# A change to a kernel

A Trainium2 kernel in raw Bass for eight cores. Each change is traced through the code before it is run; then its result is given, and at the end why.

## The inputs

From the reference program:

~~~python
kernel_name = 'mk_seq_preln_d1_jaxref_r8_7c46b5'
~~~

The reference program's inputs, by name, type and shape, before any split over the cores:

~~~text
L0_attn_x: float32 [1, 2048, 128]
L0_attn_Wq: float32 [128, 128]
L0_attn_Wkv: float32 [256, 128]
L0_attn_Wo: float32 [128, 128]
L0_ffn_w_gate: float32 [352, 128]
L0_ffn_w_up: float32 [352, 128]
L0_ffn_w_down: float32 [128, 352]
~~~

## The kernel

This version passes the check below. Parts that the changes do not touch are left out, as marked.

~~~python
from contextlib import ExitStack
import concourse.bass as bass
from concourse import mybir
F32 = mybir.dt.float32
BF16 = mybir.dt.bfloat16
I32 = mybir.dt.int32
U32 = mybir.dt.uint32
ALU = mybir.AluOpType
ACT = mybir.ActivationFunctionType
AX_X = mybir.AxisListType.X
P = 128
CORES = 8
N, D = 2048, 128
HEADS, DH = 16, 8
PAIRS = HEADS // 2
INNER = 352
BLOCK = 16
LN_EPS = 1e-5
DEN_EPS = 1e-8
MASKED = -3.0e38
CHUNK = 512
TILES = CHUNK // P
CHUNKS = N // CHUNK
KEY_TILES = N // P
OWN = N // CORES
SEGS = OWN // P
SUB = P // CORES
SUBS = OWN // SUB
GROUP = 2 * SUB
STRIP = GROUP * CORES
GROUPS = P // GROUP
QUAD = 4
QUADS = HEADS // QUAD
PARTS_MAX = 4
Q_PARTS = (0, 0, 1, 1, 0, 2)
K_PARTS = (0, 1, 0, 1, 2, 0)
STACK = 2 * DH
MAX_ROW = STACK * len(Q_PARTS)
BANKS = 7
ACC_BANK = BANKS
P_RING = 12
HALF = INNER // 2
EXPONENT = 0x7F800000
ROUND_BASE = 1.5 * 2.0 ** 22
TIE_DOWN = 1.0 - 2.0 ** -22
W_ROWS = 88
W_TILES = 2 * INNER // W_ROWS
W_JOBS = W_TILES // 2
Q_STEPS = 9
WARM_UP = 40
WARM_STEP = 3
DOWN_ROWS = HALF // 2
DOWN_TILES = INNER // DOWN_ROWS
UNITS = [(s, g) for s in range(SEGS) for g in range(QUADS)]
SETUPS = ("q", *range(CHUNKS))
SPLIT_ON_VEC = ("q", 0, 1)
POOL_STEPS = (6, 7, 8)
POOL_SPREADS = (("q", 1), (0, 2), (0, 5), (1, 1), (2, 1), (2, 2))
DIRECT_UNITS = (0, 3)
def block_no(b):
    return SETUPS.index(b)
def block_tiles(b):
    return SEGS if b == "q" else TILES
def quant_engine(job, i):
    return "pool" if i in POOL_STEPS and not (job[0] in "xh" and job[1] == SEGS - 1) else "vec"
def spread_queue(b, r):
    return "pool" if (b, r) in POOL_SPREADS else "sync"
def score_banks(s):
    banks = []
    for r in range(GROUPS):
        keys = STRIP * (GROUPS * s + r + 1)
        for n in range(keys // CHUNK):
            banks.append([(r, n * CHUNK, CHUNK, (n + 1) * CHUNK == keys, n)])
    banks.append([(r, STRIP * (GROUPS * s + r), STRIP, True, PARTS_MAX - 1) for r in range(0, GROUPS, 2)])
    return sorted(banks, key=bank_chunk)
def bank_chunk(bank):
    return max((k0 + w - 1) // CHUNK for _, k0, w, _, _ in bank)
def prob_subs(s, kt):
    return range(max(s * SUBS // SEGS, kt), (s + 1) * SUBS // SEGS)
def prob_width(s, kt):
    return SUB * len(prob_subs(s, kt))
def key_tiles(s):
    return (s + 1) * KEY_TILES // SEGS
def on_diagonal(s, kt):
    return kt >= s * KEY_TILES // SEGS
ENGINES = ("pe", "act", "vec", "pool", "sp")
START = {"pe": 6.6, "act": 1.9, "vec": 2.4, "pool": 2.7, "sp": 0.6}
LATENCY = 0.2
SAME_ENGINE = 0.1
DMA_LATENCY = 1.7
DMA_US = 0.65
POOL_DMA_US = 1.05
LOAD_US = 0.73
QUANT_US = (0.33, 0.08, 0.12, 0.25, 0.16, 0.16, 0.25, 0.25, 0.25)
JOBS = [("w", r) for r in range(W_JOBS)] + [("wd", r) for r in range(2)]
JOBS += [(name, m, half) for name in "xh" for m in range(SEGS) for half in range(2)]
STAGES = {
    "load": (("sp", LOAD_US),), "load_w": (("sp", LOAD_US),), "load_wf": (("sp", 2 * LOAD_US),),
    "warm": (("pe", 0.165),), "qp_zero": (("pool", 1.85),), "ones": (("pool", 1.85),),
    "counts": (("pool", 0.25),), "ln_rstd": (("pool", 1.2),),
    "proj_v": (("pe", 0.87), ("act", 0.5)), "part_1": (("act", 0.52),), "part_2": (("act", 0.52),),
    "max": (("vec", 0.1), ("pool", 0.9)), "max_T": (("pe", 0.11), ("act", 0.2), ("sp", 2 * DMA_US)),
    "acc": (("act", 0.2),), "out_T": (("pe", 0.11), ("vec", 0.5)), "attn_T": (("pe", 0.11), ("act", 0.2)),
    "out_proj": (("pe", 0.22), ("vec", 0.2)), "f_stats": (("vec", 0.4),), "f_rstd": (("pool", 1.2),),
# ... lines 105 to 108 left out
SHARED_USERS = {"x_T", "proj", "proj_v", "max_T", "out_T", "attn_T", "out_proj", "f_T", "gate_up", "h_T", "down_0", "down",
                "w_T", "wd_T"}
NO_BANK = {"pv", "warm", "down"}
IN_ORDER = {"load", "ones", "counts", "ln_stats", "ln_rstd", "ln_norm", "proj", "rest_1", "part_2", "part_3", "max"}
BANK_SHARE = {"score": 2, "prob": 5}
def spreads(b, queue=None):
    which = Q_PARTS if b == "q" else K_PARTS
    return [(r, part) for r, part in enumerate(which) if queue in (None, spread_queue(b, r))]
def whole_in_bank(b):
    return b in SPLIT_ON_VEC[1:]
def stages(step):
    kind, *a = step
    if kind == "score":
        u, j = a
        bank = score_banks(UNITS[u][0])[j]
        return ("pe", 0.24 + 0.11 * sum(diag for *_, diag, _ in bank)), ("vec", 0.6)
    if kind in ("prob", "pv"):
        u, kt = a
        n = prob_width(UNITS[u][0], kt)
        if kind == "pv":
            return ("pe", 0.08 + n * 0.00155),
        return ("pe", 4 * n / 2400 + 0.03 * on_diagonal(UNITS[u][0], kt)), ("act", 0.06 + 4 * n / 1200)
    if kind == "quant":
        job, i = a
        by = quant_engine(job, i)
        width = {"x": 0.25, "h": 0.72, "w": 1.0, "wd": 0.72}[job[0]]
        return (by, (0.06 + QUANT_US[i] * width) * (1 if by == "vec" else 2.6)),
    if kind == "max_T" and a[0] in DIRECT_UNITS:
        return ("pe", 0.25), ("act", 0.48)
    if kind == "spread":
        return (("sp", DMA_US) if spread_queue(*a) == "sync" else ("pool", POOL_DMA_US)),
    if kind in ("ln_stats", "ln_norm"):
        return ("vec", 0.12 + 0.28 * block_tiles(a[0]) if kind == "ln_stats" else 0.26 * block_tiles(a[0])),
    if kind == "x_T":
        return ("pe", 0.11 * block_tiles(a[0])), ("act", 0.05 + 0.11 * block_tiles(a[0]))
    if kind == "proj":
        if a[0] == "q":
            return ("pe", 0.43), ("vec", 0.6)
        return ("pe", 0.86), ("act", 0.48 if whole_in_bank(a[0]) else 0.96)
    if kind in ("rest_1", "part_3"):
        return ("vec" if a[0] in SPLIT_ON_VEC else "pool", 0.6 if a[0] in SPLIT_ON_VEC else 1.25),
    return STAGES[kind]
def drained_by(step):
    if step[0] == "proj" and whole_in_bank(step[1]):
        return ("rest_1", step[1]), "vec"
    if step[0] in ("score", "out_T", "out_proj", "gate_up", "down") or step == ("proj", "q"):
        return step, "vec"
    return step, "act"
def needs(step, eng):
    kind, *a = step
    def after(*before, extra=0.0):
        return [(before, stages(before)[-1][0], extra)]
    if kind == "load_w":
        return after("load", 0)
    if kind == "load_wf":
        return after("load", 1)
    if kind == "ln_stats":
        return after("load", a[0], extra=DMA_LATENCY) + (after("ln_norm", SETUPS[block_no(a[0]) - 2])
                                                         if block_no(a[0]) >= 2 else [])
    if kind == "proj_v" and eng == "act":
# ... lines 169 to 173 left out
    if kind == "spread":
        b, r = a
        part = (Q_PARTS if b == "q" else K_PARTS)[r]
        first = ("part_1" if b == "q" else "proj", b)
        part_there = [(first, "act", 0.0)] if part == 0 else after(("part_2", "part_3")[part - 1], b)
        return part_there + (after("ones", b) if b != "q" else after("qp_zero"))
    if kind == "score" and eng == "pe":
        blocks = ["q", bank_chunk(score_banks(UNITS[a[0]][0])[a[1]])]
        return [need for b in blocks for r, _ in spreads(b) for need in after("spread", b, r, extra=DMA_LATENCY)]
    if kind == "max" and eng == "vec":
        return [need for j in range(len(score_banks(UNITS[a[0]][0]))) for need in after("score", a[0], j)]
    if kind == "prob":
        u, kt = a
        if eng == "pe":
            return after("max_T", u, extra=0.0 if u in DIRECT_UNITS else DMA_LATENCY)
        i = PROBS.index((u, kt))
        return after("pv", *PROBS[i - P_RING]) if i >= P_RING else []
    if kind == "pv":
        u, kt = a
# ... lines 193 to 223 left out
    if kind in chain and eng == stages(step)[0][0]:
        return after(chain[kind], *a)
    return []
WARM_STEPS = [(where, i) for where, count in (("start", 44), ("x", 26), ("h", 26)) for i in range(count)]
PROBS = [(u, kt) for u, (s, _) in enumerate(UNITS) for kt in range(key_tiles(s))]
def all_steps():
    steps = [(kind, b) for kind in ("load", "ln_stats", "ln_rstd", "ln_norm", "x_T", "proj", "rest_1", "part_2", "part_3")
             for b in SETUPS]
    steps += [(kind, c) for kind in ("ones", "counts", "proj_v") for c in range(CHUNKS)]
    steps += [("warm", *w) for w in WARM_STEPS]
    steps += [("qp_zero",), ("load_w",), ("load_wf",), ("part_1", "q"), ("w_T", 0), ("w_T", 1), ("wd_T",)]
    steps += [("spread", b, r) for part in range(3) for b in SETUPS for r, p in spreads(b) if p == part]
    steps += [("score", u, j) for u, (s, _) in enumerate(UNITS) for j in range(len(score_banks(s)))]
    steps += [(kind, *p) for kind in ("prob", "pv") for p in PROBS]
    steps += [(kind, u) for kind in ("max", "max_T", "acc", "out_T") for u in range(len(UNITS))]
    steps += [("quant", job, i) for job in JOBS for i in range(Q_STEPS)]
    steps += [(kind, m) for kind in ("attn_T", "out_proj", "f_stats", "f_rstd", "f_norm", "f_T", "down_0", "down")
              for m in range(SEGS)]
    return steps + [(kind, m, half) for kind in ("gate_up", "h_T") for m in range(SEGS) for half in range(2)]
URGENT = -100.0
URGENT_PATIENCE = 0.6
PATIENCE = {"pe": 0.13, "act": 0.58, "vec": 0.03, "pool": 0.19, "sp": 0.07}
RANK = {"score": -5.81, "max": -20.66, "ffn": 6.82, "weights": 41.99, "setup": (-4.3, -3.3, -4.0, -17.8, 3.3), "proj_v": 5.9,
        "ones": 42.09, "pv_lag": -0.43}
def rank(step):
# ... lines 249 to 252 left out
    if kind in ("max", "max_T"):
        return a[0] + RANK["max"]
    if kind in ("prob", "pv"):
        return a[0] + a[1] / key_tiles(UNITS[a[0]][0]) - (RANK["pv_lag"] if kind == "pv" else 0)
    if kind in ("acc", "out_T"):
# ... lines 258 to 263 left out
    if kind in ("w_T", "wd_T", "load_wf"):
# ... lines 265 to 267 left out
    if kind in ("attn_T", "out_proj", "f_stats", "f_rstd", "f_norm", "f_T", "gate_up", "h_T", "down_0", "down"):
        return RANK["ffn"] if a[0] < SEGS - 1 else URGENT
    if kind == "warm":
        return 1000.0
    if kind == "qp_zero":
        return RANK["setup"][0] + RANK["ones"]
    if kind == "load_w":
        return RANK["setup"][1]
    if kind in ("proj_v", "counts"):
        return RANK["setup"][block_no(a[0])] + RANK["proj_v"]
    if kind == "ones":
        return RANK["setup"][block_no(a[0])] + RANK["ones"]
    return RANK["setup"][block_no(a[0])]
def make_orders():
    steps = all_steps()
    tasks = [(step, eng) for step in steps for eng, _ in stages(step)]
    time_of = {(step, eng): us for step in steps for eng, us in stages(step)}
    before, followers = {}, {task: [] for task in tasks}
    for step in steps:
        engines = [eng for eng, _ in stages(step)]
        for i, eng in enumerate(engines):
# ... lines 289 to 293 left out
    for kind in IN_ORDER:
# ... lines 295 to 310 left out
    def release(task):
        ready = max([ends[t] + extra for t, extra in before[task]], default=0.0)
        open_tasks[task[1]].append((ready, task[0]))
# ... lines 314 to 318 left out
        for eng in ENGINES:
# ... lines 320 to 336 left out
        start, eng, step = best
# ... lines 338 to 365 left out
def bass_preln_attention_fp4_ffn(nc, x_keys, x_own, w_attn, w_gate_up, w_down, out):
    orders, bank_of, held_before = make_orders()
    def numbers(eng, *kinds):
        return {s: i for i, s in enumerate(s for s in orders[eng] if s[0] in kinds)}
# ... lines 370 to 375 left out
    for eng in ("vec", "pool"):
# ... lines 377 to 379 left out
    for eng in ("act", "vec"):
        drains = [users_by_drain[s, eng] for s in orders[eng] if (s, eng) in users_by_drain]
        drain_no.update({s: (eng, i + 1) for i, s in enumerate(drains)})
    with ExitStack() as ctx:
        def sb(name, shape, dt):
            return ctx.enter_context(nc.sbuf_tensor(name, shape, dt))
        def sem(name):
            return ctx.enter_context(nc.semaphore(name))
        QP = sb("QP", [P, PAIRS, SUBS, 2, SUB], BF16)
        KP = sb("KP", [P, PAIRS, N], BF16)
        V1 = sb("V1", [P, KEY_TILES, HEADS, DH + 1], F32)
        probs = sb("probs", [P, P_RING, CHUNK], F32)
        x_sb = sb("x_sb", [P, CHUNKS, TILES, D], F32)
        x_q = sb("x_q", [P, SEGS, D], F32)
        wa = sb("wa", [P, 4 * D + 1], F32)
        wgu_in = sb("wgu_in", [W_ROWS, W_TILES, D], F32)
        wd_in = sb("wd_in", [P, INNER], F32)
        wgu_T = sb("wgu_T", [P, 2 * INNER], F32)
        wd_T = sb("wd_T", [DOWN_ROWS, DOWN_TILES, P], F32)
# ... lines 399 to 413 left out
        parts = sb("parts", [P, blocks_n, 3, CHUNK], BF16)
# ... lines 415 to 439 left out
        ps = ctx.enter_context(nc.psum_tensor("ps", [P, 8, CHUNK], F32))
        wq, wk, wv, wo = (wa[:, i * D:(i + 1) * D] for i in range(4))
        valid = wa[:, 4 * D:4 * D + 1]
        x_loaded = [sem(f"x_loaded{c}") for c in range(CHUNKS)]
        xq_loaded = sem("xq_loaded")
        w_loaded, wf_loaded = sem("w_loaded"), sem("wf_loaded")
        consts_ready, idents_ready = sem("consts_ready"), sem("idents_ready")
        qp_cleared, maxima_cleared, acc_cleared = sem("qp_cleared"), sem("maxima_cleared"), sem("acc_cleared")
        scale_set, strip_rows_set = sem("scale_set"), sem("strip_rows_set")
        ones_ready = sem("ones_ready")
        v_counted = sem("v_counted")
        pool_chain = sem("pool_chain")
        stats_done, means_done = sem("stats_done"), sem("means_done")
        rstd_done, xn_done = sem("rstd_done"), sem("xn_done")
        shared_filled = sem("shared_filled")
# ... lines 455 to 458 left out
        qk_spread = {b: sem(f"qk_spread_{b}") for b in SETUPS}
# ... lines 460 to 471 left out
        def filled(step):
            return shared_no[step] + 1
        def wait_drained(eng, step):
            if step[0] == "score":
                eng.wait_ge(score_reduced, score_no[step] + 1)
            elif step[0] == "prob":
                eng.wait_ge(prob_done, prob_no[step] + 1)
            else:
                by, n = drain_no[step]
                eng.wait_ge(shared_drained[by], n)
        def wait_quant(eng, job, i=Q_STEPS - 1):
            by, n = step_done[job, i]
            eng.wait_ge(quant_done[by], n)
        def wait_spread(eng, b):
            eng.wait_ge(qk_spread[b], 16 * len(spreads(b, "sync")))
            if spreads(b, "pool"):
                eng.wait_ge(qk_spread_2[b], 16 * len(spreads(b, "pool")))
        def tiles_until(b):
            return sum(block_tiles(k) for k in SETUPS[:block_no(b) + 1])
        def blocks(ap):
            return ap.rearrange("p (b k) -> p b k", k=BLOCK)
# ... lines 493 to 505 left out
        def split_by(b):
            return "vec" if b in SPLIT_ON_VEC else "pool"
        def split_count(b):
            return sum(split_by(k) == split_by(b) for k in SETUPS[:block_no(b) + 1])
        def split(eng, unit, step):
            kind, b = step
            n, slot = block_no(b), block_no(b)
            if kind == "rest_1":
                eng.wait_ge(part1_done, n + 1)
                whole = qk_rest[:, slot]
                if whole_in_bank(b):
                    unit.tensor_tensor(qk_rest[:, slot], ps[:, bank_of["proj", b]], parts[:, slot, 0],
                                       ALU.subtract).then_inc(shared_drained["vec"], 1)
                else:
                    wait_drained(eng, ("proj", b))
                    unit.tensor_tensor(whole, whole, parts[:, slot, 0], ALU.subtract).then_inc(rest_done[split_by(b)], 1)
            else:
                eng.wait_ge(part2_done, n + 1)
                unit.tensor_tensor(parts[:, slot, 2], qk_rest[:, slot], parts[:, slot, 1],
                                   ALU.subtract).then_inc(part3_done[split_by(b)], 1)
        def wait_rest(eng, b):
            if whole_in_bank(b):
                wait_drained(eng, ("proj", b))
            else:
                same = [k for k in SETUPS if split_by(k) == split_by(b) and not whole_in_bank(k)]
                eng.wait_ge(rest_done[split_by(b)], same.index(b) + 1)
        def wait_part(eng, b, part):
            if b == "q":
                eng.wait_ge(qp_cleared, 1)
            else:
                eng.wait_ge(ones_ready, b + 1)
            if part < 2:
                eng.wait_ge((part1_done, part2_done)[part], block_no(b) + 1)
            else:
                eng.wait_ge(part3_done[split_by(b)], split_count(b))
            if b != "q" and part == 0:
                eng.wait_ge(ones_ready, b + 1)
        def spread_to(b):
            if b == "q":
                return QP[:].rearrange("p a j h i -> p a (j h i)"), Q_PARTS
            return KP[:, :, b * CHUNK:(b + 1) * CHUNK], K_PARTS
        def quantise(eng, unit, job, i):
            data, a, m, (amax, scale, inv), rows, nb = quant_views(job)
            def per_block(ap):
                return ap.unsqueeze(2).broadcast_to([rows, nb, BLOCK])
            if i > 0:
                wait_quant(eng, job, i - 1)
            else:
                if job[0] in ("w", "wd"):
                    eng.wait_ge(wf_loaded, 32)
                elif job[0] == "x":
                    eng.wait_ge(f_norm_done, job[1] + 1)
# ... lines 558 to 576 left out
            else:
                ins = unit.tensor_tensor(blocks(data), blocks(a), per_block(scale), ALU.mult)
            ins.then_inc(quant_done[step_done[job, i][0]], 1)
        key_view = x_keys.rearrange("(c t p) d -> c p t d", t=TILES, p=P)
        own_view = x_own.rearrange("(t p) d -> p t d", p=P)
        out_view = out.rearrange("(t p) d -> t p d", p=P)
        block = ctx.enter_context(nc.Block())
        @block.sync
        def _(sp):
            for step in orders["sp"]:
                kind, *a = step
                if kind == "load" and a[0] == "q":
                    sp.dma_start(x_q[:], own_view).then_inc(xq_loaded, 16)
                elif kind == "load":
                    c = a[0]
                    sp.dma_start(x_sb[:, c], key_view[c]).then_inc(x_loaded[c], 16)
                elif kind == "load_w":
                    sp.dma_start(wa[:], w_attn).then_inc(w_loaded, 16)
                elif kind == "load_wf":
                    sp.dma_start(wgu_in[:], w_gate_up.rearrange("(r p) k -> p r k", p=W_ROWS)).then_inc(wf_loaded, 16)
                    sp.dma_start(wd_in[:], w_down).then_inc(wf_loaded, 16)
                elif kind == "spread":
                    b, r = a
                    dst, which = spread_to(b)
                    wait_part(sp, b, which[r])
                    sp.dma_start(dst[STACK * r:STACK * (r + 1)], parts[:, block_no(b), which[r]]).then_inc(qk_spread[b], 16)
                elif kind == "max_T":
                    u = a[0]
                    s, g = UNITS[u]
                    wait_drained(sp, step)
                    subs = slice(s * SUBS // SEGS, (s + 1) * SUBS // SEGS)
                    half = P // 2
                    for k in range(2):
                        sp.dma_start(QP[MAX_ROW:MAX_ROW + 3, 2 * g + k, subs].rearrange("p j h i -> p (j h i)"),
                                     neg_row[:, u, k * half:(k + 1) * half]).then_inc(neg_spread[u], 16)
                elif kind == "down":
                    m = a[0]
                    wait_drained(sp, step)
                    sp.dma_start(out_view[m], y_sb[:, m]).then_inc(y_stored, 16)
            sp.wait_ge(y_stored, 16 * SEGS)
        @block.gpsimd
        def _(pool):
            chain = [0]
            def link(ins):
                chain[0] += 1
                ins.then_inc(pool_chain, 1)
                return chain[0]
# ... lines 624 to 630 left out
            pool.wait_ge(pool_chain, a)
            nc.gpsimd.tensor_copy(ident_b[:], ident[:]).then_inc(idents_ready, 1)
            pool.wait_ge(pool_chain, b)
            nc.gpsimd.affine_select(out=strip_mask[:], in_=strip_mask[:], compare_op=ALU.is_ge, fill=MASKED,
                                    base=CORES - 1, pattern=[[-1, STRIP]], channel_multiplier=CORES).then_inc(consts_ready, 1)
            pool.wait_ge(pool_chain, c)
            nc.gpsimd.affine_select(out=prob_mask[:], in_=prob_mask[:], compare_op=ALU.is_ge, fill=MASKED,
                                    base=CORES - 1, pattern=[[0, QUAD], [CORES, SUB]],
                                    channel_multiplier=-1).then_inc(consts_ready, 1)
            for step in orders["pool"]:
                kind, *a = step
                if kind == "ln_rstd":
# ... lines 643 to 646 left out
                    pool.wait_ge(pool_chain, n)
                    nc.gpsimd.tensor_tensor(rstd[:, k, 0:t], var_eps[:, k, 0:t], minus_half[:, 0:t],
                                            ALU.pow).then_inc(rstd_done, 1)
                elif kind == "qp_zero":
                    nc.gpsimd.memset(QP[:].rearrange("p a j h i -> p (a j h i)").bitcast(U32), 0).then_inc(qp_cleared, 1)
                elif kind == "ones":
                    c = a[0]
                    nc.gpsimd.memset(KP[:, :, c * CHUNK:(c + 1) * CHUNK].bitcast(U32),
                                     0x3F803F80).then_inc(ones_ready, 1)
                elif kind == "counts":
                    c = a[0]
                    counts = nc.gpsimd.memset(V1[:, c * TILES:(c + 1) * TILES, :, DH:DH + 1], 1.0)
                    if c > 0:
                        counts.then_inc(v_counted, 1)
                    else:
                        n = link(counts)
                        pool.wait_ge(pool_chain, n)
                        pool.wait_ge(w_loaded, 16)
                        nc.gpsimd.tensor_scalar(V1[:, 0, :, DH], V1[:, 0, :, DH], valid, None,
                                                ALU.mult).then_inc(v_counted, 1)
                elif kind == "spread":
                    b, r = a
                    dst, which = spread_to(b)
                    wait_part(pool, b, which[r])
                    pool.dma_start(dst[STACK * r:STACK * (r + 1)],
                                   parts[:, block_no(b), which[r]]).then_inc(qk_spread_2[b], 16)
                elif kind in ("rest_1", "part_3"):
                    split(pool, nc.gpsimd, step)
                elif kind == "quant":
                    quantise(pool, nc.gpsimd, *a)
                elif kind == "max":
# ... lines 678 to 685 left out
                    pool.wait_ge(pool_chain, n)
                    nc.gpsimd.tensor_tensor(third, neg_rest[:, u], second, ALU.subtract).then_inc(neg_parts_done, 1)
                elif kind == "f_rstd":
                    m = a[0]
# ... lines 690 to 695 left out
        def _(act):
            for step in orders["act"]:
                kind, *a = step
                if kind == "prob":
                    u, kt = a
                    i, n = prob_no[step], QUAD * prob_width(UNITS[u][0], kt)
                    act.wait_ge(prob_filled, i + 1)
# ... lines 703 to 712 left out
                elif kind == "part_1":
                    wait_drained(act, ("proj", "q"))
                    nc.scalar.copy(parts[:, 0, 0], qk_rest[:, 0]).then_inc(part1_done, 1)
                elif kind == "part_2":
                    b = a[0]
                    wait_rest(act, b)
                    nc.scalar.copy(parts[:, block_no(b), 1], qk_rest[:, block_no(b)]).then_inc(part2_done, 1)
                elif kind == "proj":
                    b = a[0]
                    n, slot = block_no(b), block_no(b)
                    bank = bank_of[step]
                    act.wait_ge(shared_filled, filled(step))
                    nc.scalar.copy(parts[:, slot, 0], ps[:, bank]).then_inc(part1_done, 1)
                    if not whole_in_bank(b):
                        nc.scalar.copy(qk_rest[:, slot], ps[:, bank]).then_inc(shared_drained["act"], 1)
# ... lines 728 to 733 left out
                elif kind in ("x_T", "proj_v", "max_T", "attn_T", "f_T", "h_T", "w_T", "wd_T"):
# ... lines 735 to 740 left out
                    elif kind == "proj_v":
# ... lines 742 to 744 left out
                        if c == 0:
                            act.wait_ge(w_loaded, 16)
                            nc.scalar.activation(V1[:, 0, :, 0:DH], heads[:, 0], ACT.Copy, scale=valid)
                            heads, first = heads[:, 1:], 1
                        last = nc.scalar.copy(V1[:, first:(c + 1) * TILES, :, 0:DH], heads)
                    elif kind == "max_T":
                        u = a[0]
                        s, g = UNITS[u]
                        if u in DIRECT_UNITS:
                            act.wait_ge(qp_cleared, 1)
                            first = s * SUBS // SEGS
                            for r in range(GROUPS):
                                last = nc.scalar.copy(QP[MAX_ROW:MAX_ROW + 3, 2 * g:2 * g + 2, first + 2 * r:first + 2 * r + 2],
                                                      ps[MAX_ROW:MAX_ROW + 3, bank, r * P:(r + 1) * P].rearrange(
                                                          "p (a f h i) -> p a f h i", a=2, f=2, h=2))
# ... lines 760 to 773 left out
        def _(vec):
            nc.vector.memset(ps[:, ACC_BANK, 0:P], 0.0).then_inc(acc_cleared, 1)
            half_rows = P // 2
            for head in range(2):
                for col in range(2):
                    nc.vector.memset(head_scale[head * half_rows:(head + 1) * half_rows, col:col + 1],
                                     DH ** -0.5 if head == col else 0.0).then_inc(scale_set, 1)
            nc.vector.memset(part_max[:], MASKED).then_inc(maxima_cleared, 1)
            vec.wait_ge(idents_ready, 1)
            for k in range(2):
                rows = ident[:, 0:GROUP].rearrange("p (f i) -> p f i", f=2).unsqueeze(2).broadcast_to([P, 2, 2, SUB])
                nc.vector.tensor_copy(strip_rows[:, k], rows).then_inc(strip_rows_set, 1)
            for step in orders["vec"]:
                kind, *a = step
                if kind == "score":
# ... lines 789 to 793 left out
                    if i == 0:
                        vec.wait_ge(maxima_cleared, 1)
                    filled_bank = ps[:, bank_of[step]]
                    if len(bank) == 1:
# ... lines 798 to 802 left out
                elif kind == "max":
                    u = a[0]
                    vec.wait_ge(score_reduced, last_score[u])
                    nc.vector.tensor_reduce(neg_max[:, u], part_max[:, u], AX_X, ALU.max, negate=True).then_inc(neg_max_done, 1)
                elif kind == "ln_stats":
                    b = a[0]
                    n, until = block_no(b), tiles_until(b)
                    if b == "q":
                        vec.wait_ge(xq_loaded, 16)
                    else:
                        vec.wait_ge(x_loaded[b], 16)
                    tokens = x_q if b == "q" else x_sb[:, b]
                    for t in range(block_tiles(b)):
                        nc.vector.bn_stats(stats[:, n, t], tokens[:, t]).then_inc(stats_done, 1)
                    vec.wait_ge(stats_done, until)
                    for t in range(block_tiles(b)):
                        nc.vector.bn_aggr(mean_var[:, n, t], stats[:, n, t]).then_inc(means_done, 1)
                elif kind == "ln_norm":
                    b = a[0]
# ... lines 822 to 839 left out
                elif kind == "out_T":
# ... lines 841 to 844 left out
                    heads = ps[:, bank, 0:P].rearrange("p (h r) -> p h r", h=QUAD)
                    nc.vector.tensor_scalar(den[:, u], heads[:, :, DH], DEN_EPS, None, ALU.add).then_inc(den_done, 1)
                    vec.wait_ge(den_done, u + 1)
                    nc.vector.reciprocal(rden[:, u], den[:, u]).then_inc(rden_done, 1)
                    vec.wait_ge(rden_done, u + 1)
                    nc.vector.tensor_tensor(
# ... lines 851 to 853 left out
                elif kind == "out_proj":
                    m = a[0]
                    bank = bank_of[step]
                    vec.wait_ge(shared_filled, filled(step))
                    nc.vector.tensor_tensor(x1[:, m], ps[:, bank, 0:D], x_q[:, m], ALU.add).then_inc(shared_drained["vec"], 1)
                elif kind == "f_stats":
                    m = a[0]
                    wait_drained(vec, ("out_proj", m))
                    nc.vector.bn_stats(f_stats[:, m], x1[:, m]).then_inc(f_stats_done, 1)
                    vec.wait_ge(f_stats_done, m + 1)
                    nc.vector.bn_aggr(f_mean_var[:, m], f_stats[:, m]).then_inc(f_means_done, 1)
                elif kind == "f_norm":
                    m = a[0]
# ... lines 867 to 882 left out
                elif kind == "down":
                    m = a[0]
                    bank = bank_of[step]
                    vec.wait_ge(shared_filled, filled(step))
                    nc.vector.tensor_tensor(y_sb[:, m], ps[:, bank, 0:D], x1[:, m], ALU.add).then_inc(shared_drained["vec"], 1)
        @block.tensor
        def _(pe):
            def take(step):
                if step in held_before:
                    wait_drained(pe, held_before[step])
                return bank_of[step]
            pe.wait_ge(idents_ready, 1)
            def idle(products):
                for _ in range(products):
                    pe.matmul(ps[:, ACC_BANK, P:2 * P], ident_b[:], ident_b[:], start=True, stop=True, skip_group_check=True)
            pe.wait_ge(acc_cleared, 1)
            idle(WARM_UP)
            chunks_seen = set()
            for step in orders["pe"]:
                kind, *a = step
                if kind == "score":
# ... lines 904 to 906 left out
                    banks = score_banks(s)[j]
                    if i == 0:
                        wait_spread(pe, "q")
                        pe.wait_ge(qp_cleared, 1)
                        pe.wait_ge(consts_ready, 2)
                        pe.wait_ge(strip_rows_set, 2)
                    for c in range(bank_chunk(banks) + 1):
                        if c not in chunks_seen:
                            chunks_seen.add(c)
                            wait_spread(pe, c)
                            pe.wait_ge(ones_ready, c + 1)
                    slot = take(step)
                    col = 0
                    for r, k0, w, diagonal, _ in banks:
                        sub = 2 * (GROUPS * s + r)
                        for k in range(2):
                            mm = pe.matmul(ps[k * P // 2:(k + 1) * P // 2, slot, col:col + w],
                                           QP[:, 2 * g + k, sub:sub + 2].rearrange("p j h i -> p (j h i)"),
                                           KP[:, 2 * g + k, k0:k0 + w], start=(col == 0), stop=True, skip_group_check=True)
                        col += w
                        if diagonal:
                            mm = pe.matmul(ps[:, slot, col - STRIP:col], strip_rows[:].rearrange("p k f h i -> p (k f h i)"),
                                           strip_mask[:], start=False, stop=True, skip_group_check=True)
                    mm.then_inc(score_filled, 1)
                elif kind == "prob":
                    u, kt = a
                    s, g = UNITS[u]
                    subs, w = prob_subs(s, kt), 2 * prob_width(s, kt)
                    if kt == 0:
                        if u in DIRECT_UNITS:
                            wait_drained(pe, ("max_T", u))
                        else:
                            pe.wait_ge(neg_spread[u], 32)
                    tile = ps[:, take(step), 0:2 * w]
                    for k in range(2):
                        mm = pe.matmul(tile[:, k * w:(k + 1) * w], KP[:, 2 * g + k, kt * P:(kt + 1) * P],
                                       QP[:, 2 * g + k, subs.start:subs.stop].rearrange("p j h i -> p (j h i)"),
                                       start=(k == 0), stop=True, skip_group_check=True)
                    if on_diagonal(s, kt):
                        mm = pe.matmul(tile.rearrange("p (k w) -> p k w", k=2)[:, :, 0:2 * SUB], ident_b[:],
                                       prob_mask[:].rearrange("p (k w) -> p k w", k=2), start=False, stop=True,
                                       skip_group_check=True)
                    mm.then_inc(prob_filled, 1)
                elif kind == "pv":
                    u, kt = a
# ... lines 952 to 954 left out
                    if g == 0 and kt % TILES == 0:
                        wait_drained(pe, ("proj_v", kt // TILES))
                        pe.wait_ge(v_counted, kt // TILES + 1)
                    if kt == 0 and u == 0:
                        pe.wait_ge(acc_cleared, 1)
                    elif kt == 0:
                        pe.wait_ge(acc_drained, u)
                    for h in range(QUAD):
                        k, head = divmod(h, 2)
                        tile = probs[:, i % P_RING, 2 * k * n:2 * (k + 1) * n].rearrange("p (j h i) -> p j h i", h=2, i=SUB)
                        mm = pe.matmul(ps[32 * h:32 * h + DH + 1, ACC_BANK, P - n:P].rearrange("p (j i) -> p j i", i=SUB),
                                       V1[:, kt, g * QUAD + h, :], tile[:, :, head], start=(kt == 0),
                                       stop=(kt == key_tiles(s) - 1), skip_group_check=True)
                    mm.then_inc(pv_done, 1)
                elif kind == "warm":
                    idle(WARM_STEP)
                elif kind in SHARED_USERS:
# ... lines 972 to 977 left out
                    elif kind == "proj":
                        n, w = block_no(a[0]), block_tiles(a[0]) * P
                        wait_drained(pe, ("x_T", a[0]))
                        if a[0] == "q":
                            pe.wait_ge(w_loaded, 16)
                        mm = pe.matmul(bank[:, 0:w], wq if a[0] == "q" else wk, xn_T[:, n, 0:w], start=True, stop=True)
                    elif kind == "proj_v":
# ... lines 985 to 1011 left out
                    elif kind == "gate_up":
                        m, half = a
                        wait_drained(pe, ("f_T", m))
                        if (m, half) == (0, 0):
                            wait_drained(pe, ("w_T", 0))
                            wait_drained(pe, ("w_T", 1))
                        for k in range(2):
                            w0 = k * INNER + half * HALF
# ... lines 1020 to 1027 left out
                    elif kind in ("down_0", "down"):
                        m, half = a[0], int(kind == "down")
                        wait_drained(pe, ("h_T", m, half))
                        if kind == "down_0" and m == 0:
                            wait_drained(pe, ("wd_T",))
                        for j in range(2 * half, 2 * half + 2):
                            mm = pe.matmul(bank[:, 0:D], hq_T[:, m, j], wd_T[:, j], start=(j == 0), stop=(j == DOWN_TILES - 1))
# ... lines 1035 to 1041 left out
                    else:
                        for r in range(2):
                            wait_quant(pe, ("wd", r))
                        for j in range(DOWN_TILES):
                            mm = pe.transpose(ps[0:DOWN_ROWS, b, j * P:(j + 1) * P],
                                              wd_in[:, j * DOWN_ROWS:(j + 1) * DOWN_ROWS], ident[:])
                    mm.then_inc(shared_filled, 1)
def kernel(L0_attn_x, L0_attn_Wq, L0_attn_Wkv, L0_attn_Wo, L0_ffn_w_gate, L0_ffn_w_up, L0_ffn_w_down):
    import numpy as np
# ... lines 1051 to 1053 left out
    def by_input(w):
        return np.ascontiguousarray(np.asarray(w).T)
    def pairs_last(w):
        return np.ascontiguousarray(np.asarray(w).reshape(PAIRS, 2, DH, D).transpose(3, 1, 2, 0).reshape(D, D))
    x = np.asarray(L0_attn_x).reshape(N, D)
    wkv = np.asarray(L0_attn_Wkv)
    w_attn = [pairs_last(L0_attn_Wq), pairs_last(wkv[:D]), by_input(wkv[D:]), by_input(L0_attn_Wo)]
    in_maps = []
    for core in range(CORES):
        copies = CORES - 1 - core
        counts = (np.arange(P) >= copies).astype(np.float32).reshape(P, 1)
        in_maps.append({
            "x_keys": np.concatenate([np.repeat(x[0:1], copies, axis=0), x[:N - copies]]),
            "x_own": np.ascontiguousarray(x[core::CORES]),
            "w_attn": np.concatenate([*w_attn, counts], axis=1),
            "w_gate_up": np.concatenate([np.asarray(L0_ffn_w_gate), np.asarray(L0_ffn_w_up)]),
            "w_down": np.ascontiguousarray(L0_ffn_w_down),
        })
    nc = bacc.Bacc("TRN2", target_bir_lowering=False, num_devices=1)
    args = [nc.dram_tensor(n, a.shape, mb.dt.from_np(a.dtype), kind="ExternalInput").ap() for n, a in in_maps[0].items()]
    out = nc.dram_tensor("out", (OWN, D), mb.dt.float32, kind="ExternalOutput").ap()
# ... lines 1075 to 1078 left out
~~~

## The check

Each version is built for the chip and then run in the instruction-level simulator with its race detector on. The run must end, and the outputs must be finite and agree with the reference within bounds. A version can fail by a data race, a semaphore race, a deadlock, NaN or inf, wrong values, a read of memory that it has not written, or a refusal by the build. The simulator fills memory that was never written with NaN and refuses most reads of bytes that still belong to an earlier tile.

## Change 1, to the kernel above

~~~diff
--- before.py
+++ after.py
@@ -34,8 +34,9 @@
 PARTS_MAX = 4
 Q_PARTS = (0, 0, 1, 1, 0, 2)
 K_PARTS = (0, 1, 0, 1, 2, 0)
-STACK = 2 * DH
-MAX_ROW = STACK * len(Q_PARTS)
+PRODUCTS = len(Q_PARTS)
+MAX_ROW = 2 * DH * PRODUCTS
+SUM_ROWS = MAX_ROW + 3
 BANKS = 7
 ACC_BANK = BANKS
 P_RING = 12
@@ -95,8 +96,8 @@
 JOBS = [("w", r) for r in range(W_JOBS)] + [("wd", r) for r in range(2)]
 JOBS += [(name, m, half) for name in "xh" for m in range(SEGS) for half in range(2)]
 STAGES = {
-    "load": (("sp", LOAD_US),), "load_w": (("sp", LOAD_US),), "load_wf": (("sp", 2 * LOAD_US),),
-    "warm": (("pe", 0.165),), "qp_zero": (("pool", 1.85),), "ones": (("pool", 1.85),),
+    "load": (("sp", LOAD_US),), "load_w": (("act", 0.1),), "load_wf": (("sp", 2 * LOAD_US),),
+    "warm": (("pe", 0.165),), "ones": (("sp", DMA_US),),
     "counts": (("pool", 0.25),), "ln_rstd": (("pool", 1.2),),
     "proj_v": (("pe", 0.87), ("act", 0.5)), "part_1": (("act", 0.52),), "part_2": (("act", 0.52),),
     "max": (("vec", 0.1), ("pool", 0.9)), "max_T": (("pe", 0.11), ("act", 0.2), ("sp", 2 * DMA_US)),
@@ -109,7 +110,7 @@
 SHARED_USERS = {"x_T", "proj", "proj_v", "max_T", "out_T", "attn_T", "out_proj", "f_T", "gate_up", "h_T", "down_0", "down",
                 "w_T", "wd_T"}
 NO_BANK = {"pv", "warm", "down"}
-IN_ORDER = {"load", "ones", "counts", "ln_stats", "ln_rstd", "ln_norm", "proj", "rest_1", "part_2", "part_3", "max"}
+IN_ORDER = {"load", "counts", "ln_stats", "ln_rstd", "ln_norm", "proj", "rest_1", "part_2", "part_3", "max"}
 BANK_SHARE = {"score": 2, "prob": 5}
 def spreads(b, queue=None):
     which = Q_PARTS if b == "q" else K_PARTS
@@ -158,8 +159,6 @@
     kind, *a = step
     def after(*before, extra=0.0):
         return [(before, stages(before)[-1][0], extra)]
-    if kind == "load_w":
-        return after("load", 0)
     if kind == "load_wf":
         return after("load", 1)
     if kind == "ln_stats":
@@ -176,7 +175,7 @@
         part = (Q_PARTS if b == "q" else K_PARTS)[r]
         first = ("part_1" if b == "q" else "proj", b)
         part_there = [(first, "act", 0.0)] if part == 0 else after(("part_2", "part_3")[part - 1], b)
-        return part_there + (after("ones", b) if b != "q" else after("qp_zero"))
+        return part_there
     if kind == "score" and eng == "pe":
         blocks = ["q", bank_chunk(score_banks(UNITS[a[0]][0])[a[1]])]
         return [need for b in blocks for r, _ in spreads(b) for need in after("spread", b, r, extra=DMA_LATENCY)]
@@ -185,7 +184,7 @@
     if kind == "prob":
         u, kt = a
         if eng == "pe":
-            return after("max_T", u, extra=0.0 if u in DIRECT_UNITS else DMA_LATENCY)
+            return after("max_T", u, extra=0.0 if u in DIRECT_UNITS else DMA_LATENCY) + after("ones", extra=DMA_LATENCY)
         i = PROBS.index((u, kt))
         return after("pv", *PROBS[i - P_RING]) if i >= P_RING else []
     if kind == "pv":
@@ -229,9 +228,9 @@
 def all_steps():
     steps = [(kind, b) for kind in ("load", "ln_stats", "ln_rstd", "ln_norm", "x_T", "proj", "rest_1", "part_2", "part_3")
              for b in SETUPS]
-    steps += [(kind, c) for kind in ("ones", "counts", "proj_v") for c in range(CHUNKS)]
+    steps += [(kind, c) for kind in ("counts", "proj_v") for c in range(CHUNKS)]
     steps += [("warm", *w) for w in WARM_STEPS]
-    steps += [("qp_zero",), ("load_w",), ("load_wf",), ("part_1", "q"), ("w_T", 0), ("w_T", 1), ("wd_T",)]
+    steps += [("ones",), ("load_w",), ("load_wf",), ("part_1", "q"), ("w_T", 0), ("w_T", 1), ("wd_T",)]
     steps += [("spread", b, r) for part in range(3) for b in SETUPS for r, p in spreads(b) if p == part]
     steps += [("score", u, j) for u, (s, _) in enumerate(UNITS) for j in range(len(score_banks(s)))]
     steps += [(kind, *p) for kind in ("prob", "pv") for p in PROBS]
@@ -269,14 +268,12 @@
         return RANK["ffn"] if a[0] < SEGS - 1 else URGENT
     if kind == "warm":
         return 1000.0
-    if kind == "qp_zero":
-        return RANK["setup"][0] + RANK["ones"]
+    if kind == "ones":
+        return RANK["setup"][0]
     if kind == "load_w":
         return RANK["setup"][1]
     if kind in ("proj_v", "counts"):
         return RANK["setup"][block_no(a[0])] + RANK["proj_v"]
-    if kind == "ones":
-        return RANK["setup"][block_no(a[0])] + RANK["ones"]
     return RANK["setup"][block_no(a[0])]
 def make_orders():
     steps = all_steps()
@@ -444,9 +441,9 @@
         xq_loaded = sem("xq_loaded")
         w_loaded, wf_loaded = sem("w_loaded"), sem("wf_loaded")
         consts_ready, idents_ready = sem("consts_ready"), sem("idents_ready")
-        qp_cleared, maxima_cleared, acc_cleared = sem("qp_cleared"), sem("maxima_cleared"), sem("acc_cleared")
+        maxima_cleared, acc_cleared = sem("maxima_cleared"), sem("acc_cleared")
         scale_set, strip_rows_set = sem("scale_set"), sem("strip_rows_set")
-        ones_ready = sem("ones_ready")
+        ones_ready, ones_spread = sem("ones_ready"), sem("ones_spread")
         v_counted = sem("v_counted")
         pool_chain = sem("pool_chain")
         stats_done, means_done = sem("stats_done"), sem("means_done")
@@ -530,16 +527,10 @@
                 same = [k for k in SETUPS if split_by(k) == split_by(b) and not whole_in_bank(k)]
                 eng.wait_ge(rest_done[split_by(b)], same.index(b) + 1)
         def wait_part(eng, b, part):
-            if b == "q":
-                eng.wait_ge(qp_cleared, 1)
-            else:
-                eng.wait_ge(ones_ready, b + 1)
             if part < 2:
                 eng.wait_ge((part1_done, part2_done)[part], block_no(b) + 1)
             else:
                 eng.wait_ge(part3_done[split_by(b)], split_count(b))
-            if b != "q" and part == 0:
-                eng.wait_ge(ones_ready, b + 1)
         def spread_to(b):
             if b == "q":
                 return QP[:].rearrange("p a j h i -> p a (j h i)"), Q_PARTS
@@ -577,8 +568,6 @@
             else:
                 ins = unit.tensor_tensor(blocks(data), blocks(a), per_block(scale), ALU.mult)
             ins.then_inc(quant_done[step_done[job, i][0]], 1)
-        key_view = x_keys.rearrange("(c t p) d -> c p t d", t=TILES, p=P)
-        own_view = x_own.rearrange("(t p) d -> p t d", p=P)
         out_view = out.rearrange("(t p) d -> t p d", p=P)
         block = ctx.enter_context(nc.Block())
         @block.sync
@@ -586,20 +575,22 @@
             for step in orders["sp"]:
                 kind, *a = step
                 if kind == "load" and a[0] == "q":
-                    sp.dma_start(x_q[:], own_view).then_inc(xq_loaded, 16)
+                    sp.dma_start(x_q[:], x_own).then_inc(xq_loaded, 16)
                 elif kind == "load":
                     c = a[0]
-                    sp.dma_start(x_sb[:, c], key_view[c]).then_inc(x_loaded[c], 16)
-                elif kind == "load_w":
-                    sp.dma_start(wa[:], w_attn).then_inc(w_loaded, 16)
+                    sp.dma_start(x_sb[:, c], x_keys[c]).then_inc(x_loaded[c], 16)
+                elif kind == "ones":
+                    sp.wait_ge(ones_ready, 1)
+                    sp.dma_start(KP[MAX_ROW:SUM_ROWS, 1:PAIRS],
+                                 KP[MAX_ROW:SUM_ROWS, 0:1].broadcast_to([SUM_ROWS - MAX_ROW, PAIRS - 1, N])).then_inc(ones_spread, 16)
                 elif kind == "load_wf":
-                    sp.dma_start(wgu_in[:], w_gate_up.rearrange("(r p) k -> p r k", p=W_ROWS)).then_inc(wf_loaded, 16)
+                    sp.dma_start(wgu_in[:], w_gate_up).then_inc(wf_loaded, 16)
                     sp.dma_start(wd_in[:], w_down).then_inc(wf_loaded, 16)
                 elif kind == "spread":
                     b, r = a
                     dst, which = spread_to(b)
                     wait_part(sp, b, which[r])
-                    sp.dma_start(dst[STACK * r:STACK * (r + 1)], parts[:, block_no(b), which[r]]).then_inc(qk_spread[b], 16)
+                    sp.dma_start(dst[r:MAX_ROW:PRODUCTS], parts[:, block_no(b), which[r]]).then_inc(qk_spread[b], 16)
                 elif kind == "max_T":
                     u = a[0]
                     s, g = UNITS[u]
@@ -647,12 +638,6 @@
                     pool.wait_ge(pool_chain, n)
                     nc.gpsimd.tensor_tensor(rstd[:, k, 0:t], var_eps[:, k, 0:t], minus_half[:, 0:t],
                                             ALU.pow).then_inc(rstd_done, 1)
-                elif kind == "qp_zero":
-                    nc.gpsimd.memset(QP[:].rearrange("p a j h i -> p (a j h i)").bitcast(U32), 0).then_inc(qp_cleared, 1)
-                elif kind == "ones":
-                    c = a[0]
-                    nc.gpsimd.memset(KP[:, :, c * CHUNK:(c + 1) * CHUNK].bitcast(U32),
-                                     0x3F803F80).then_inc(ones_ready, 1)
                 elif kind == "counts":
                     c = a[0]
                     counts = nc.gpsimd.memset(V1[:, c * TILES:(c + 1) * TILES, :, DH:DH + 1], 1.0)
@@ -668,7 +653,7 @@
                     b, r = a
                     dst, which = spread_to(b)
                     wait_part(pool, b, which[r])
-                    pool.dma_start(dst[STACK * r:STACK * (r + 1)],
+                    pool.dma_start(dst[r:MAX_ROW:PRODUCTS],
                                    parts[:, block_no(b), which[r]]).then_inc(qk_spread_2[b], 16)
                 elif kind in ("rest_1", "part_3"):
                     split(pool, nc.gpsimd, step)
@@ -696,7 +681,9 @@
         def _(act):
             for step in orders["act"]:
                 kind, *a = step
-                if kind == "prob":
+                if kind == "load_w":
+                    nc.scalar.dma_start(wa[:], w_attn).then_inc(w_loaded, 16)
+                elif kind == "prob":
                     u, kt = a
                     i, n = prob_no[step], QUAD * prob_width(UNITS[u][0], kt)
                     act.wait_ge(prob_filled, i + 1)
@@ -751,7 +738,6 @@
                         u = a[0]
                         s, g = UNITS[u]
                         if u in DIRECT_UNITS:
-                            act.wait_ge(qp_cleared, 1)
                             first = s * SUBS // SEGS
                             for r in range(GROUPS):
                                 last = nc.scalar.copy(QP[MAX_ROW:MAX_ROW + 3, 2 * g:2 * g + 2, first + 2 * r:first + 2 * r + 2],
@@ -779,6 +765,7 @@
                     nc.vector.memset(head_scale[head * half_rows:(head + 1) * half_rows, col:col + 1],
                                      DH ** -0.5 if head == col else 0.0).then_inc(scale_set, 1)
             nc.vector.memset(part_max[:], MASKED).then_inc(maxima_cleared, 1)
+            nc.vector.memset(KP[MAX_ROW:SUM_ROWS, 0].bitcast(U32), 0x3F803F80).then_inc(ones_ready, 1)
             vec.wait_ge(idents_ready, 1)
             for k in range(2):
                 rows = ident[:, 0:GROUP].rearrange("p (f i) -> p f i", f=2).unsqueeze(2).broadcast_to([P, 2, 2, SUB])
@@ -907,22 +894,20 @@
                     banks = score_banks(s)[j]
                     if i == 0:
                         wait_spread(pe, "q")
-                        pe.wait_ge(qp_cleared, 1)
                         pe.wait_ge(consts_ready, 2)
                         pe.wait_ge(strip_rows_set, 2)
                     for c in range(bank_chunk(banks) + 1):
                         if c not in chunks_seen:
                             chunks_seen.add(c)
                             wait_spread(pe, c)
-                            pe.wait_ge(ones_ready, c + 1)
                     slot = take(step)
                     col = 0
                     for r, k0, w, diagonal, _ in banks:
                         sub = 2 * (GROUPS * s + r)
                         for k in range(2):
                             mm = pe.matmul(ps[k * P // 2:(k + 1) * P // 2, slot, col:col + w],
-                                           QP[:, 2 * g + k, sub:sub + 2].rearrange("p j h i -> p (j h i)"),
-                                           KP[:, 2 * g + k, k0:k0 + w], start=(col == 0), stop=True, skip_group_check=True)
+                                           QP[0:MAX_ROW, 2 * g + k, sub:sub + 2].rearrange("p j h i -> p (j h i)"),
+                                           KP[0:MAX_ROW, 2 * g + k, k0:k0 + w], start=(col == 0), stop=True, skip_group_check=True)
                         col += w
                         if diagonal:
                             mm = pe.matmul(ps[:, slot, col - STRIP:col], strip_rows[:].rearrange("p k f h i -> p (k f h i)"),
@@ -933,14 +918,16 @@
                     s, g = UNITS[u]
                     subs, w = prob_subs(s, kt), 2 * prob_width(s, kt)
                     if kt == 0:
+                        if u == 0:
+                            pe.wait_ge(ones_spread, 16)
                         if u in DIRECT_UNITS:
                             wait_drained(pe, ("max_T", u))
                         else:
                             pe.wait_ge(neg_spread[u], 32)
                     tile = ps[:, take(step), 0:2 * w]
                     for k in range(2):
-                        mm = pe.matmul(tile[:, k * w:(k + 1) * w], KP[:, 2 * g + k, kt * P:(kt + 1) * P],
-                                       QP[:, 2 * g + k, subs.start:subs.stop].rearrange("p j h i -> p (j h i)"),
+                        mm = pe.matmul(tile[:, k * w:(k + 1) * w], KP[0:SUM_ROWS, 2 * g + k, kt * P:(kt + 1) * P],
+                                       QP[0:SUM_ROWS, 2 * g + k, subs.start:subs.stop].rearrange("p j h i -> p (j h i)"),
                                        start=(k == 0), stop=True, skip_group_check=True)
                     if on_diagonal(s, kt):
                         mm = pe.matmul(tile.rearrange("p (k w) -> p k w", k=2)[:, :, 0:2 * SUB], ident_b[:],
@@ -1055,6 +1042,8 @@
         return np.ascontiguousarray(np.asarray(w).T)
     def pairs_last(w):
         return np.ascontiguousarray(np.asarray(w).reshape(PAIRS, 2, DH, D).transpose(3, 1, 2, 0).reshape(D, D))
+    def by_partition(tiles):
+        return np.ascontiguousarray(np.swapaxes(tiles, -3, -2))
     x = np.asarray(L0_attn_x).reshape(N, D)
     wkv = np.asarray(L0_attn_Wkv)
     w_attn = [pairs_last(L0_attn_Wq), pairs_last(wkv[:D]), by_input(wkv[D:]), by_input(L0_attn_Wo)]
@@ -1063,10 +1052,10 @@
         copies = CORES - 1 - core
         counts = (np.arange(P) >= copies).astype(np.float32).reshape(P, 1)
         in_maps.append({
-            "x_keys": np.concatenate([np.repeat(x[0:1], copies, axis=0), x[:N - copies]]),
-            "x_own": np.ascontiguousarray(x[core::CORES]),
+            "x_keys": by_partition(np.concatenate([np.repeat(x[0:1], copies, axis=0), x[:N - copies]]).reshape(CHUNKS, TILES, P, D)),
+            "x_own": by_partition(x[core::CORES].reshape(SEGS, P, D)),
             "w_attn": np.concatenate([*w_attn, counts], axis=1),
-            "w_gate_up": np.concatenate([np.asarray(L0_ffn_w_gate), np.asarray(L0_ffn_w_up)]),
+            "w_gate_up": by_partition(np.concatenate([np.asarray(L0_ffn_w_gate), np.asarray(L0_ffn_w_up)]).reshape(W_TILES, W_ROWS, D)),
             "w_down": np.ascontiguousarray(L0_ffn_w_down),
         })
     nc = bacc.Bacc("TRN2", target_bir_lowering=False, num_devices=1)
~~~

### Trace

1. The diff in order.
- Constants: `STACK` goes; `PRODUCTS` = 6, `MAX_ROW` = 96, `SUM_ROWS` = 99.
- `STAGES`: `load_w` moves from sp to act; `qp_zero` goes; `ones` becomes one sp step.
- `IN_ORDER`, `needs`, `all_steps`, `rank`: edges for the old memsets go; prob on pe gains `after("ones", extra=DMA_LATENCY)`.
- Semaphores: `qp_cleared` goes, `ones_spread` comes.
- `wait_part`: the waits on `qp_cleared` and `ones_ready` go.
- sp: the three loads take pre-arranged inputs; new `ones` DMA; spreads write `dst[r:MAX_ROW:PRODUCTS]`.
- Pool: two memset steps go; its spread gets the same stride.
- ACT: issues `load_w`; the direct max_T loses its `qp_cleared` wait.
- VectorE: new memset of `KP[96:99, 0]`.
- PE: score contracts rows 0:96, prob rows 0:99; a wait on `ones_spread` at prob (0,0).
- Host: `by_partition` on three inputs.

2. Does the strided spread cover each row once? For r=0 the rows are 0, 6, ..., 90 (16 rows); r=2 gives 2, ..., 92; r=5 gives 5, ..., 95. The six sets are disjoint and fill 0..95. The destination is [16, 8, 512] (QP: 16·2·16 = 512 columns) and the source `parts[:, slot, part]` is [128, 512]: 65,536 elements each, in the same order as before. Source row 8x+a lands on row 6x+r, pair a. QP and KP use the same mapping, so row 6x+r holds `Q_PARTS[r]` of element x against `K_PARTS[r]` of element x. The contraction is a permutation of the old one.

3. Is a partition step of 6 legal for these writes? The exact one-row step the Trainium skill demands is a rule for compute engines; for DMA it says the partition comes from dim 0 alone, and here the step sits in dim 0. Pairs and columns stay within the partition row. Of a limit on the size of dim 0's step in a DMA the skill does not say. Two spreads with different r interleave rows but share no byte, so memory accesses do not conflict.

4. What did the removed memsets initialise, and who reads it now? The old qp_zero filled QP rows 96..127 before max_T. Score now reads `QP[0:MAX_ROW, ...]` and `KP[0:MAX_ROW, ...]`: rows 0..95, all from spreads, guarded by `wait_spread(pe, "q")` and `wait_spread(pe, c)`. Rows 99..127 have no printed reader. Prob reads rows 96..98 of QP for pairs 2g, 2g+1 and subs of segment s. For direct unit 0 (s=0, g=0), first=0, and r=0..3 writes subs 0:2, 2:4, 4:6, 6:8 of pairs 0:2. `prob_subs(0, kt)` is range(kt, 8), inside that. Unit 3 (g=3) writes pairs 6:8. For unit 4 (s=1, g=0) the sp DMAs write subs 8:16 of pairs 0 and 1, and kt=0 reads range(8, 16); kt=15 reads sub 15. The waits are `wait_drained(pe, ("max_T", u))` or `neg_spread[u]` at 32. No unwritten QP byte is reached.

5. KP rows 96..98: VectorE writes `KP[MAX_ROW:SUM_ROWS, 0].bitcast(U32)`, [3, 1024] words. The start partition 96 is a quadrant start that ACT already uses. Could a VectorE fp32 path round 0x3F803F80? Its set bits run from 29 down to 7, 23 bits, so fp32 holds it exactly; the bytes are bf16 1.0 twice either way.

6. The copy to pairs 1..7: the source `KP[96:99, 0:1]` broadcasts [3,1,2048] to [3,7,2048]; the destination `KP[96:99, 1:8]` is [3,7,2048]. The skill allows a source to repeat in a DMA. `sp.wait_ge(ones_ready, 1)` follows the memset's only increment. Source and destination pairs are disjoint. PE's `wait_ge(ones_spread, 16)` needs the full count of one DMA, and through sp's wait it also covers the memset of pair 0.

7. Is that PE wait before every prob? It sits only at u=0, kt=0. PE program order must place (0,0) first. Unit 0 is direct, rank is `a[0] + a[1]/key_tiles`, `max` is in `IN_ORDER`, and the ring dependence `PROBS[i - P_RING]` plus `acc_drained` u assume unit order. The selecting lines of `make_orders` are partly left out. Earlier reads by score touch rows below 96 only. The printed ranks put (0,0) first.

8. Deadlock through `ones`? VectorE issues its memset before `vec.wait_ge(idents_ready, 1)`, after unguarded memsets, so sp gets its value no matter where `ones` falls in sp's order. The prob edge on `("ones",)` matches the tuple in `all_steps`, and `rank` returns `RANK["setup"][0]` without touching `a[0]`.

9. `load_w` on ACT: `nc.scalar.dma_start` is HWDGE and needs no wait. ACT itself waits `w_loaded` in proj_v c=0, so load_w must come earlier in ACT's order. load_w has no printed predecessor, has rank -3.3, and ACT starts at 1.9 with nothing else loaded. The `needs` lines for proj and proj_v are partly left out; an `after("load_w")` there would follow the stage's engine automatically. PE proj q and Pool counts wait on the same single increment to 16. No cycle appears.

10. Waits lost from `wait_part`: the part waits remain. Part 0 of q needs `part1_done` ≥ 1, chunk 3 needs 5; the copies into `parts` precede these increments. The removed waits ordered spreads after memsets over the same rows, and those memsets are gone. The direct copy's lost wait likewise ordered it after the removed memset; nothing else printed writes those QP rows for that unit. A changed schedule could reorder part_1 q against proj 0 on ACT, where counts matter; ranks -4.3 against -3.3 and the timing (0.43+0.6 against 0.43+0.86) favour q, and the remaining lines are left out.

11. Inputs. x_keys: 2048×128 → (4,4,128,128), axes swapped → (4,128,4,128); `x_keys[c]` is [128,4,128], as `x_sb[:, c]`. x_own: (2,128,128) → (128,2,128), as `x_q`. w_gate_up: 704 rows → (8,88,128) → (88,8,128), as `wgu_in`. Each equals the old rearranged view. `wf_loaded` still reaches 32.

12. Matmul legality: K=96 and K=99 start at partition 0 on both operands; the wd transpose path already contracts over other row counts such as 88 for down. Accumulation flags, banks and output partitions are unchanged. The mask matmul with K=128 accumulates into the same columns, which is independent of K.

13. Weighing. No printed read lacks a writer and no printed wait lacks its increment. The riskiest new access is prob's read of KP rows 96..98 in pairs 1..7, closed by `pe.wait_ge(ones_spread, 16)` given unit order. The leftover risks are unseen uses of `STACK`, `qp_zero` or old `ones` tuples, and the new schedule. The forecast is a pass.

Verdict before the run: it passes the check (chance of passing: 82 in 100).

### Result

The version passed the check. It also gave the right result on a Trainium2 chip.

## Why change 1 passed

A near version failed with a data race:

~~~text
RaceCondition: Serialization hazard (Pool instruction with Q7 core 6 writing SBUF partitions 96-111 then Pool instruction with Q7 core 0 writing SBUF partitions 96-111): the earlier instruction is Pool instruction #13 and engine Pool is only synchronized with Pool instructions through #10 when the current instruction issues; two Q7 cores both reading, or both writing, the same 16 SBUF partitions at the same time can corrupt data and hang the Pool engine (seen on trn2 hardware). Make the Pool engine wait for the earlier instruction's completion before it issues the current one.
Earlier instruction:
[cut]
~~~

From that version to this one:

~~~diff
--- before.py
+++ after.py
@@ -98,5 +98,5 @@
 STAGES = {
     "load": (("sp", LOAD_US),), "load_w": (("act", 0.1),), "load_wf": (("sp", 2 * LOAD_US),),
-    "warm": (("pe", 0.165),), "ones": (("pool", 0.95), ("sp", DMA_US)),
+    "warm": (("pe", 0.165),), "ones": (("sp", DMA_US),),
     "counts": (("pool", 0.25),), "ln_rstd": (("pool", 1.2),),
     "proj_v": (("pe", 0.87), ("act", 0.5)), "part_1": (("act", 0.52),), "part_2": (("act", 0.52),),
@@ -639,6 +639,4 @@
                     nc.gpsimd.tensor_tensor(rstd[:, k, 0:t], var_eps[:, k, 0:t], minus_half[:, 0:t],
                                             ALU.pow).then_inc(rstd_done, 1)
-                elif kind == "ones":
-                    nc.gpsimd.memset(KP[MAX_ROW:SUM_ROWS, 0].bitcast(U32), 0x3F803F80).then_inc(ones_ready, 1)
                 elif kind == "counts":
                     c = a[0]
@@ -768,4 +766,5 @@
                                      DH ** -0.5 if head == col else 0.0).then_inc(scale_set, 1)
             nc.vector.memset(part_max[:], MASKED).then_inc(maxima_cleared, 1)
+            nc.vector.memset(KP[MAX_ROW:SUM_ROWS, 0].bitcast(U32), 0x3F803F80).then_inc(ones_ready, 1)
             vec.wait_ge(idents_ready, 1)
             for k in range(2):
~~~

The version holds because the small ones fill is not a Pool instruction. `KP[MAX_ROW:SUM_ROWS, 0]` starts at partition 96 and spans 3 rows, and `nc.vector.memset(KP[MAX_ROW:SUM_ROWS, 0].bitcast(U32), 0x3F803F80).then_inc(ones_ready, 1)` puts it on VectorE. The sp copy waits on `ones_ready`, and PE waits on `ones_spread` at 16 before the first prob.

The near version issued the same memset as `nc.gpsimd.memset`, scheduled by `"ones": (("pool", 0.95), ("sp", DMA_US))`. In a Pool compute instruction the Q7 cores are counted from the operand's start partition. So core 0 served partitions 96-111, which core 6 serves in an instruction starting at 0 (16·6 = 96). The message reports exactly this pair of cores. Pool was synchronised only through #10 while the earlier write was #13, and the branch had no wait before its memset. Instruction #13 itself is cut; likely it is one of the setup writes over all partitions.

The Trainium skill says consecutive Pool instructions are no barrier between Q7 cores; that two cores writing the same 16 partitions is a hazard comes from the message. In the kernel before the change, the fills of `QP[:]` and `KP[:, :, ...]` started at partition 0, so each core kept its own 16 partitions.

The trace in hindsight. The forecast was right. Steps 5, 6 and 8 decided it: the ones rows are written by VectorE, copied after `ones_ready` and awaited through `ones_spread`. Their reasons for the data flow hold, but none asks what the same fill would do on Pool, where a start at 96 changes the core map. Step 12 is false in "the wd transpose path already contracts over other row counts such as 88": `wd_in` is [P, INNER], so that transpose contracts 128 rows; 88 is the first dimension of `wd_T`, used by down. Steps 7, 9 and 10 rested partly on left-out scheduling lines; the pass settles those doubts for the order actually built.

To carry over. When a memset is narrowed from all partitions to a few rows at a nonzero start partition, check on Pool that the rows each Q7 core writes, counted from that start, do not meet rows that another core writes in an earlier or later Pool instruction with no wait or explicit drain between the two.
